# A change to a kernel

A Trainium2 kernel in raw Bass. Each change is traced through the code before it is run; then its result is given, and at the end why.

## The inputs

The reference program's inputs, by name, type and shape:

~~~text
x: float32 [8, 128, 256]
ctx_2048: float32 [8, 128, 256]
g_xattn: float32 [2]
g_ffn: float32 [2]
L0_xattn_ssm_kernel: float32 [16, 256]
L0_xattn_D: float32 [16]
L0_ffn_base_W: float32 [256, 256]
L0_ffn_router_W: float32 [32, 256]
L0_ffn_A: float32 [64, 256]
L0_ffn_B: float32 [256, 64]
L0_ffn_biases: float32 [64]
L1_xattn_wq: float32 [256, 256]
L1_xattn_bq: float32 [256]
L1_xattn_wkv: float32 [512, 256]
L1_xattn_bkv: float32 [512]
L1_xattn_wp: float32 [256, 256]
L1_xattn_bp: float32 [256]
L1_ffn_gate: float32 [8, 256]
L1_ffn_expert_bias: float32 [8]
L1_ffn_w1: float32 [8, 128, 256]
L1_ffn_w2: float32 [8, 256, 128]
L1_ffn_w3: float32 [8, 128, 256]
L1_ffn_shared_w1: float32 [128, 256]
L1_ffn_shared_w2: float32 [256, 128]
L1_ffn_shared_w3: float32 [128, 256]
~~~

## The kernel

This version passes the check below. Parts that the changes do not touch are left out, as marked.

~~~python
from contextlib import ExitStack
import concourse.bass as bass
from concourse import mybir
F32 = mybir.dt.float32
BF16 = mybir.dt.bfloat16
F16 = mybir.dt.float16
ALU = mybir.AluOpType
ACT = mybir.ActivationFunctionType
AX = mybir.AxisListType
P = 128
VW = 32
NB = 8
DM = 256
NH0, HD0 = 16, 8
NL = DM // P
NH1, HD1 = 16, 16
NR, RP, TOPK = 64, 2, 8
NE, HID = 8, 128
GT = 4
NG = NB // GT
EPS = 1e-5
QMAX = 127.0
SMIN = 1e-8
LORA = TOPK * 16.0 / TOPK
ROUND = 1.5 * 2.0 ** 23
HALF0 = 1536.0
ROUND_H = ROUND + 0x6600
GONE = -3.0e38
FULL = 3.0e38
NS = 14
RING = 6
XS = 8
BOTH = (3, 4, 5)
ROWS_AT = {1: (4, 5), 2: (6,), 3: (7,), 6: (8,), 7: (9,), 8: (10,), 9: (11, 12), 10: (13,), 11: (14,), 12: (15,)}
D_AT, BIAS_AT = 0, NH0
BV_AT = BIAS_AT + NR
BP_AT = BV_AT + DM
EB_AT = BP_AT + DM
G_AT = EB_AT + NE
ROWS = G_AT + 4
class Steps:
    def __init__(self, eng, sem):
        self.eng, self.sem, self.n = eng, sem, 0
    def mark(self, ins):
        ins.then_inc(self.sem, 1)
        self.n += 1
    def wait(self):
        self.eng.wait_ge(self.sem, self.n)
def build(nc, x, ctxr, kern, consts, rows, cols, wff, bt, wkv, wqp, gate, w1, w3, w2, sw1, sw3, sw2, out):
    with ExitStack() as ctx:
        def sb(name, shape, dt=F32):
            return ctx.enter_context(nc.sbuf_tensor(name, shape, dt))
        def sem(name):
            return ctx.enter_context(nc.semaphore(name))
        PS = ctx.enter_context(nc.psum_tensor("PS", [P, 8, 512], F32))
        X = sb("X", [P, NB, DM])
        CT = sb("CT", [P, NL, NB, P])
        T_R = sb("T_R", [P, NH0 * 2 * P])
# ... lines 59 to 61 left out
        WST = sb("WST", [P, 2, 2048])
        QT = sb("QT", [P, NL, NB, P])
        CON = sb("CON", [P, 2 * P + 2])
        ROW = sb("ROW", [P, ROWS])
        COL = sb("COL", [P, 4])
        WFF = sb("WFF", [P, NL, 352])
        BT = sb("BT", [NR, DM])
        WKV = sb("WKV", [P, NL, 2 * DM])
        WQP = sb("WQP", [P, 4, DM])
        IDB = sb("IDB", [P, P], BF16)
        IDH = sb("IDH", [P, P], F16)
        KP = sb("KP", [NH0, 384])
        lagged = nc.dram_tensor("lagged", [NH0, 384], F32).ap()
        TG = sb("TG", [P, 4])
        NMR = sb("NMR", [P, NB])
        MV = sb("MV", [P, NB, 2])
        ST6 = sb("ST6", [P, NB, 6])
        RS = sb("RS", [P, NB])
        LNV = sb("LNV", [P, NB])
        EPSC = sb("EPSC", [P, 1])
        HALFM = sb("HALFM", [P, 1])
        WS = sb("WS", [P, 4])
        WR = sb("WR", [P, 4])
        SWPB = sb("SWPB", [P, DM])
        BPG = sb("BPG", [P, DM])
        ONES = sb("ONES", [P, P])
        SM = sb("SM", [P, 512])
        I = CON[:, 0:P]
        T = T_R[:, :].rearrange("p (h c) -> p h c", h=NH0)
        J = CON[:, P:2 * P]
        KV = R1[:, 0:RING * 1024].rearrange("p (s c n) -> p s c n", s=RING, c=NL * NB)
        PR = R2[:, :].rearrange("p (c i h j) -> p c i h j", c=NL * NB, i=8, h=NH0)
        MASK = CON[:, 2 * P:2 * P + 2]
        def carve(region, at=0):
            at = [at]
            def take(n, dt=F32):
                a = at[0]
                words = n if dt is F32 else n // 2
                at[0] += words
                v = region[:, a:a + words]
                return v if dt is F32 else v.bitcast(dt)
            return take
        t = carve(T_R)
        FZ = t(2 * DM).rearrange("p (a d) -> p a d", a=2)
        FZT = t(2 * DM).rearrange("p (a k n) -> p a k n", a=2, k=NL)
        FE = t(2 * 32).rearrange("p (a n) -> p a n", a=2)
        FE1 = t(2 * 32).rearrange("p (a n) -> p a n", a=2)
        FS = t(2 * 32).rearrange("p (a n) -> p a n", a=2)
        FL = t(2 * NR).rearrange("p (a n) -> p a n", a=2)
        FR = t(2 * NR).rearrange("p (a n) -> p a n", a=2)
        FSP = t(2 * NR).rearrange("p (a n) -> p a n", a=2)
        FM8 = t(2 * 8).rearrange("p (a n) -> p a n", a=2)
        FSUM = t(2)
        FRS = t(2)
        FMG = t(2 * NR).rearrange("p (a n) -> p a n", a=2)
        FMT = t(2 * P).rearrange("p (a n) -> p a n", a=2)
        t = carve(R1)
        KT = t(NB * 2 * P).rearrange("p (c b m) -> p c b m", b=NB, c=2)
        V = t(NB * NH1 * VW).rearrange("p (b h d) -> p b h d", b=NB, h=NH1)
# ... lines 121 to 126 left out
        GW = t(NL * NE).rearrange("p (k n) -> p k n", k=NL)
        HST = t(512)
        XPB = t(NB * DM).rearrange("p (b d) -> p b d", b=NB)
        Z0 = XPB
        t = carve(R3)
        WQI = t(4 * DM, BF16).rearrange("p (w k n) -> p w k n", w=2, k=NL)
        WQT = t(4 * DM).rearrange("p (a n) -> p a n", a=4)
        WQB = t(4 * DM, BF16).rearrange("p (a n) -> p a n", a=4)
        DG = t(2 * P).rearrange("p (a n) -> p a n", a=2)
        t = carve(R2)
        AZ = t(2 * DM).rearrange("p (a d) -> p a d", a=2)
        AT_ = t(2 * DM).rearrange("p (a d) -> p a d", a=2)
        ATH = AT_[:, :, :].rearrange("p a d -> p (a d)").bitcast(F16).rearrange("p (a d w) -> p a d w", a=2, w=2)
        AQT = t(2 * DM, BF16).rearrange("p (a k n) -> p a k n", a=2, k=NL)
        AQH = t(2 * DM).rearrange("p (a c n) -> p a c n", a=2, c=2)
        O = t(2 * DM).rearrange("p (a d) -> p a d", a=2)
        OT_ = t(2 * DM).rearrange("p (a d) -> p a d", a=2)
        OTH = OT_[:, :, :].rearrange("p a d -> p (a d)").bitcast(F16).rearrange("p (a d w) -> p a d w", a=2, w=2)
        OQT = t(2 * DM, BF16).rearrange("p (a k n) -> p a k n", a=2, k=NL)
        KBD = t(2 * 4 * P).rearrange("p (a c s m) -> p a c s m", a=2, c=2, s=2)
        SS = t(2 * 16 * P).rearrange("p (a k m) -> p a k m", a=2, k=16)
        ET = t(2 * 16 * P).rearrange("p (a k n) -> p a k n", a=2, k=16)
# ... lines 149 to 151 left out
        Y = t(2 * DM).rearrange("p (a d) -> p a d", a=2)
        OTS = t(2 * 512).rearrange("p (a n) -> p a n", a=2)
        t = carve(R2)
        MX = QT[:, :, :, :].rearrange("p a b n -> p (a b n)").rearrange("p (b d) -> p b d", b=NB)
        s_at = carve(SS[:, :, :, :].rearrange("p a k m -> p (a k m)"))
        XB = s_at(XS * GT * DM, BF16).rearrange("p (a b d) -> p a b d", a=XS, b=GT)
        s_at = carve(ET[:, :, :, :].rearrange("p a k n -> p (a k n)"))
        XBT = s_at(XS * NL * 512, BF16).rearrange("p (a j k n) -> p a j k n", a=XS, j=GT, k=NL)
        t2 = carve(CT[:, :, :, :].rearrange("p a b n -> p (a b n)"))
        MZT = t2(NG * NL * 512).rearrange("p (g k n) -> p g k n", g=NG, k=NL)
        HS = t(2 * 512).rearrange("p (a n) -> p a n", a=2)
        HT = t(2 * 512, BF16).rearrange("p (a n) -> p a n", a=2)
        AM, AS, AR = SM[:, 0:8], SM[:, 8:16], SM[:, 16:24]
        OM, OS, OR = SM[:, 24:32], SM[:, 32:40], SM[:, 40:48]
        MX1 = SM[:, 48:48 + 32].rearrange("p (a k) -> p a k", a=2)
        RO = SM[:, 80:80 + 32].rearrange("p (a k) -> p a k", a=2)
        take = carve(SM, 112)
        GE, GE1, GS, GM = (take(GT * NE).rearrange("p (b n) -> p b n", b=GT) for _ in range(4))
        GR, GL = (take(GT * NS).rearrange("p (b n) -> p b n", b=GT) for _ in range(2))
        GG = take(NB * NE).rearrange("p (b n) -> p b n", b=NB)
        L = {n: sem("ld_" + n) for n in ("x0", "x1", "kern", "lag", "g", "ctx", "ctx1", "k0", "k1", "k2", "k3", "con", "row", "col", "wff", "bt", "wkv",
# ... lines 173 to 220 left out
        v_dg = sem("v_dg")
        a_ln, a_rs, a_z, a_zq = (sem(n) for n in (
            "a_ln",
            "a_rs",
            "a_z",
            "a_zq"))
        a_tr, a_zt, a_mm, a_q0, a_qt, a_q = (sem(n) for n in (
            "a_tr",
            "a_zt",
            "a_mm",
# ... lines 231 to 233 left out
        a_s0 = sem("a_s0")
        a_sa = sem("a_sa")
        a_s, a_mx, a_sub, a_et, a_ex, a_pv = (sem(n) for n in (
            "a_s",
            "a_mx",
            "a_sub",
            "a_et",
            "a_ex",
# ... lines 242 to 248 left out
            "o_mm",
            "o_y",
            "x3"))
        o_sc = sem("o_sc")
        a_zp = sem("a_zp")
        o_qp = sem("o_qp")
        y_d, x3_d = sem("y_d"), sem("x3_d")
        m_ln, m_rs, m_z, m_tr, m_zt, m_gl, m_ge, m_gt = (sem(n) for n in (
            "m_ln",
            "m_rs",
            "m_z",
            "m_tr",
            "m_zt",
# ... lines 262 to 275 left out
        PREP = 9
        NPR = 5
        PAIRS = 44
        FOLD0 = 2
        FOLD_H = 10
        FOLD1 = 4
        WARM = 26
        FRT = 8
        AZT = 4
        ONT = 5
        LATE = 3
        MGT = 2 * GT + 4
        block = ctx.enter_context(nc.Block())
        AB = NL * NB
        CTH = CT[:, :, :, :].rearrange("p a b n -> p (a b) n")
        QTH = QT[:, :, :, :].rearrange("p a b n -> p (a b) n")
        def q_bank(b):
            return PS[:, 4 + b // 2, DM * (b % 2):DM * (b % 2) + DM]
        def upper(eng, h, lo=0, hi=AB):
            k = CTH[:, lo:hi, HD0 * h:HD0 * h + HD0]
            return eng.tensor_tensor(KV[:, h % RING, lo:hi, 0:32].rearrange("p c (i j) -> p c i j", i=4),
                                     k[:, :, 0:4].unsqueeze(3).to_broadcast([P, hi - lo, 4, 8]),
                                     k.unsqueeze(2).to_broadcast([P, hi - lo, 4, 8]), ALU.mult)
        def middle(eng, h, lo=0, hi=AB):
            k = CTH[:, lo:hi, HD0 * h + 4:HD0 * h + 8]
            return eng.tensor_tensor(KV[:, h % RING, lo:hi, 32:40].rearrange("p c (i j) -> p c i j", i=2),
                                     k[:, :, 0:2].unsqueeze(3).to_broadcast([P, hi - lo, 2, 4]),
                                     k.unsqueeze(2).to_broadcast([P, hi - lo, 2, 4]), ALU.mult)
        def lower(eng, h, lo=0, hi=AB):
            k = CTH[:, lo:hi, HD0 * h + 6:HD0 * h + 8]
            return eng.tensor_tensor(KV[:, h % RING, lo:hi, 40:44].rearrange("p c (i j) -> p c i j", i=2),
                                     k.unsqueeze(3).to_broadcast([P, hi - lo, 2, 2]),
                                     k.unsqueeze(2).to_broadcast([P, hi - lo, 2, 2]), ALU.mult)
        def f_bank(b):
            return 5 if b == NB - 1 else 2 + b % 2
        def route_bank(b):
            return 5 if b == NB - 1 else 6 + b % 2
        def v_bank(b):
            return 5 if b < NB - 2 else 4
        def a_bank(b):
            return 4 if b < 2 else 6
        def o_bank(b):
            return 6 if b < NB - LATE else (b - NB + LATE) % 2
        def acc(g, j):
            return PS[:, ((0, 1), (6, 0))[g][j // 2], DM * (j % 2):DM * (j % 2) + DM]
        GE_AT = 4
        LOG = 512 - GT * NE
        TC = [0, 2, 4, 10, NH0]
        PLAIN = 2
        UNITS = NG * (NE + 1)
        HALF = DM
        def gates_done(g):
            return MGT * (g + 1) - g
        def roots(b):
            return b if b < GT else b - 1
        def expert(v):
            return v - v // (NE + 1) - 1
        def unit(u):
            return u + 1 + u // NE
        @block.sync
        def _(sp):
            def lags(n, src):
                lo, hi = TC[n], TC[n + 1]
                sp.dma_start(T[:, lo:hi, :], bass.AP(src.tensor, lo * 384, [[1, P], [384, hi - lo], [1, 2 * P]])
                             ).then_inc(L["k%d" % n], 16)
            def rows_in(n):
                sp.dma_start(X[:, GT * n:GT * n + GT, :], x[:, GT * n:GT * n + GT, :]).then_inc(L["x%d" % n], 16)
# ... lines 343 to 361 left out
            def store(b):
                sp.wait_ge(x4, b + 1)
                sp.dma_start(out[b], X[:, b, :]).then_inc(stored, 16)
# ... lines 365 to 379 left out
        def _(pool):
            nc.gpsimd.memset(ONES[:, :], 1.0).then_inc(ones_s, 1)
            nc.gpsimd.memset(HALFM[:, :], -0.5).then_inc(ones_s, 1)
            nc.gpsimd.memset(EPSC[:, :], EPS).then_inc(ones_s, 1)
            nc.gpsimd.memset(GL[:, :, :], FULL).then_inc(ones_s, 1)
            pool.wait_ge(L["kern"], 16)
            nc.gpsimd.tensor_tensor(KP[:, P - 1:P], KP[:, P - 1:P], KP[:, 383:384], ALU.add).then_inc(lag0, 1)
            pool.wait_ge(L["ctx"], 16)
            upper(nc.gpsimd, 1, 0, NB).then_inc(kv_p, 1)
            middle(nc.gpsimd, 1, 0, NB).then_inc(kv_p, 1)
            lower(nc.gpsimd, 1, 0, NB).then_inc(kv_p, 1)
            pool.wait_ge(L["ctx1"], 16)
            upper(nc.gpsimd, 1, NB, AB).then_inc(kv_p, 1)
            middle(nc.gpsimd, 1, NB, AB).then_inc(kv_p, 1)
            lower(nc.gpsimd, 1, NB, AB).then_inc(kv_p, 1)
            for h in range(2, NH0):
                if h >= RING:
                    pool.wait_ge(conv, h - RING + 1)
                if h == 3:
                    pool.wait_ge(nmr, 2)
                upper(nc.gpsimd, h).then_inc(kv_p, 1)
                middle(nc.gpsimd, h).then_inc(kv_p, 1)
                lower(nc.gpsimd, h).then_inc(kv_p, 1)
            def bias_values(b):
                pool.wait_ge(vev, min(b, NB - 2) + 1)
                v = V[:, b, :, 0:HD1]
                nc.gpsimd.tensor_tensor(v, v, ROW[:, BV_AT:BV_AT + DM].rearrange("p (h d) -> p h d", h=NH1), ALU.add
                                        ).then_inc(v_b, 1)
            def block_keys(b):
                if b == 0:
                    pool.wait_ge(kev, 2)
                if b == GT:
                    pool.wait_ge(kev, 2 * NG)
                if b == 2:
                    pool.wait_ge(a_s0, 2)
                elif b > 2:
                    pool.wait_ge(a_s, b - 2)
                for c in range(2):
                    nc.gpsimd.tensor_tensor(KBD[:, b % 2, c], KT[:, c, b, :].unsqueeze(1).to_broadcast([P, 2, P]),
                                            MASK.unsqueeze(2).to_broadcast([P, 2, P]), ALU.mult).then_inc(kbd, 1)
            def bias_rows(b):
                pool.wait_ge(x2, b + 1)
                nc.gpsimd.tensor_tensor(XPB[:, b, :], X[:, b, :], BPG[:, :], ALU.add).then_inc(xpb, 1)
            def rows(b):
                pool.wait_ge(a_rs, 2 * (b + 1))
                nc.gpsimd.tensor_scalar(NMR[:, b:b + 1], MV[:, b, 0:1], -1.0, None, ALU.mult).then_inc(a_zp, 1)
                pool.wait_ge(a_zq, b - 1)
                pool.wait_ge(a_zp, 2 * (b - GT) + 1)
                nc.gpsimd.tensor_scalar(AZ[:, b % 2, :], X[:, b, :], NMR[:, b:b + 1], RS[:, b:b + 1],
                                        ALU.add, ALU.mult).then_inc(a_zp, 1)
            def o_round(b):
                pool.wait_ge(o_n, ONT * (b + 1))
                if b >= 2:
                    pool.wait_ge(o_tr, b - 1)
                nc.gpsimd.tensor_scalar(OT_[:, b % 2, :], O[:, b % 2, :], OR[:, b:b + 1], ROUND_H,
                                        ALU.mult, ALU.add).then_inc(o_qp, 1)
            def finish(b):
                pool.wait_ge(o_y, b + 1)
                nc.gpsimd.tensor_tensor(Y[:, b % 2, :], Y[:, b % 2, :], SWPB[:, :], ALU.mult).then_inc(o_sc, 1)
                pool.wait_ge(o_sc, b + 1)
                nc.gpsimd.tensor_tensor(X[:, b, :], Y[:, b % 2, :], XPB[:, b, :], ALU.add).then_inc(x3, 1)
            def late_rstd(b):
                pool.wait_ge(m_ln, 2 * (b + 1))
                nc.gpsimd.tensor_scalar(LNV[:, b:b + 1], MV[:, b, 1:2], EPS, None, ALU.add).then_inc(m_rp, 1)
                pool.wait_ge(m_rp, 2 * roots(b) + 1)
                nc.gpsimd.tensor_tensor(RS[:, b:b + 1], LNV[:, b:b + 1], HALFM[:, 0:1], ALU.pow).then_inc(m_rp, 1)
            def expert_rows(u):
                g, e = divmod(u, NE)
                pool.wait_ge(m_gt, gates_done(g))
                if u == 0:
                    pool.wait_ge(a_et, 4 * NB)
                if u >= XS:
                    pool.wait_ge(e_td[u % XS], 16 * (u // XS))
                for j in range(2):
                    b = GT * g + j
                    nc.gpsimd.tensor_scalar(XB[:, u % XS, j, :], MX[:, b, :], GG[:, b, e:e + 1], 1.0,
                                            ALU.mult, ALU.mult).then_inc(e_xb, 1)
            def fold_sums(b, lo, hi):
                pool.wait_ge(prod, NPR * hi)
                pair = PR[:, :, :, :, :].rearrange("p (a b) i h j -> p b a i (h j)", a=NL)[:, b]
                at = slice(HD0 * lo, HD0 * hi)
                nc.gpsimd.tensor_tensor(pair[:, :, 0:4, at], pair[:, :, 0:4, at], pair[:, :, 4:8, at], ALU.add
                                        ).then_inc(fold, 1)
            def fold_again(b):
                pool.wait_ge(fold, NB - FOLD0 + b - FOLD0 + 1)
                pair = PR[:, :, :, :, :].rearrange("p (a b) i h j -> p b a i (h j)", a=NL)[:, b]
                nc.gpsimd.tensor_tensor(pair[:, :, 0:2], pair[:, :, 0:2], pair[:, :, 2:4], ALU.add
                                        ).then_inc(fold_more, 1)
            for b in range(FOLD0, NB):
                fold_sums(b, 0, FOLD_H)
            for b in range(FOLD0, NB):
# ... lines 471 to 473 left out
                if b == FOLD0 + 3:
                    pool.wait_ge(conv, NH0)
                    nc.gpsimd.memset(V[:, :, :, 16:17], 1.0).then_inc(v_ones, 1)
                    nc.gpsimd.memset(V[:, :, :, 17:VW], 0.0).then_inc(v_ones, 1)
            fold_again(FOLD1)
            fold_again(FOLD1 + 1)
# ... lines 480 to 499 left out
                    rows(b + 1)
                if b >= 6:
                    finish(b - 6)
                bias_rows(b)
                if b >= 4:
                    o_round(b - 4)
            for b in (1, 2):
                late_rstd(b)
                finish(b + 1)
                o_round(b + 3)
            finish(NB - LATE - 1)
            late_rstd(GT)
            expert_rows(0)
# ... lines 513 to 522 left out
        def _(act):
# ... lines 524 to 530 left out
            def rstd(sem_in, count, lo, hi, done, base):
                act.wait_ge(sem_in, count)
                nc.scalar.activation(LNV[:, lo:hi], MV[:, lo:hi, 1:2].rearrange("p a b -> p (a b)"), ACT.Ln,
                                     bias=EPSC[:, 0:1]).then_inc(done, 1)
                act.wait_ge(done, base + 1)
                nc.scalar.activation(RS[:, lo:hi], LNV[:, lo:hi], ACT.Exp, scale=-0.5).then_inc(done, 1)
# ... lines 537 to 575 left out
            def keys_out(u):
                g, c = divmod(u, 2)
                act.wait_ge(ktr, u + 1)
                nc.scalar.activation(KT[:, c, GT * g:GT * g + GT, :],
                                     PS[:, 4, :].rearrange("p (b m) -> p b m", b=GT),
                                     ACT.Identity, bias=COL[:, 2 + c:3 + c]).then_inc(kev, 1)
            def values_out(b):
                if b == 0:
                    act.wait_ge(v_ones, 2)
                act.wait_ge(vtr, b + 1)
                if b == NB - 2:
                    nc.scalar.copy(V[:, b:NB, :, 0:HD1],
                                   PS[:, v_bank(b), :].rearrange("p (b h d) -> p b h d", b=2, h=NH1)).then_inc(vev, 1)
                    return
                nc.scalar.copy(V[:, b, :, 0:HD1], PS[:, v_bank(b), 0:DM].rearrange("p (h d) -> p h d", h=NH1)
                               ).then_inc(vev, 1)
            def f_rstd(b):
                rstd(f_ln, 2 * (b + 1), b, b + 1, f_rs, 2 * b)
            def f_evac(b):
                act.wait_ge(f_tr, b + 1)
                nc.scalar.copy(FZT[:, b % 2, :, :],
                               PS[:, f_bank(b), 0:DM].rearrange("p (k n) -> p k n", k=NL)
                               ).then_inc(f_zt, 1)
            def f_exp(b):
                act.wait_ge(f_mm, b + 1)
                nc.scalar.activation(FE[:, b % 2, :], PS[:, route_bank(b), 0:32], ACT.Exp, scale=-1.0
                                     ).then_inc(f_ex, 1)
            def f_mev(b):
                act.wait_ge(f_mt, b + 1)
                nc.scalar.activation(FMT[0:NR, b % 2, :], PS[0:NR, f_bank(b), 0:P], ACT.Copy, scale=LORA
                                     ).then_inc(f_me, 1)
            def a_rstd(b):
                rstd(a_ln, 2 * (b + 1), b, b + 1, a_rs, 2 * b)
            def a_zq_(b):
                act.wait_ge(a_z, AZT * (b + 1) - max(0, b + 1 - GT))
                if b >= 2:
                    act.wait_ge(a_tr, b - 1)
                nc.scalar.activation(AT_[:, b % 2, :], AZ[:, b % 2, :], ACT.Copy, bias=ROUND_H, scale=AR[:, b:b + 1]
                                     ).then_inc(a_zq, 1)
            def a_zt_(b):
                act.wait_ge(a_tr, b + 1)
                nc.scalar.activation(AQT[:, b % 2, :, :],
                                     PS[:, a_bank(b), 0:P].bitcast(F16).rearrange("p (k n) -> p k n", k=NL),
                                     ACT.Copy, bias=-HALF0).then_inc(a_zt, 1)
            def a_q0_(b):
                act.wait_ge(a_mm, b + 1)
                nc.scalar.activation(Q0[:, b % 2, :], PS[:, a_bank(b), P:P + DM], ACT.Copy, scale=AS[:, b:b + 1]
                                     ).then_inc(a_q0, 1)
            def a_q_(b):
                act.wait_ge(a_qt, b + 1)
                for c in range(2):
                    nc.scalar.activation(AQH[:, b % 2, c, :], PS[:, a_bank(b), P * c:P * c + P], ACT.Identity,
                                         bias=COL[:, c:c + 1], scale=WS[:, c:c + 1]).then_inc(a_q, 1)
            def a_last_subtract(b):
                act.wait_ge(a_mx, 2 * b + 2)
                if b >= 2:
                    act.wait_ge(a_et, 4 * (b - 1))
                for j in range(4):
                    h = 12 + j
                    nc.scalar.activation(SS[:, b % 2, h, :], PS[:, 3, P * j:P * j + P], ACT.Identity,
                                         bias=MX1[:, b % 2, h:h + 1]).then_inc(a_sa, 1)
            def a_exp(b, k):
                act.wait_ge(a_et, 4 * b + k + 1)
                nc.scalar.activation(ET[:, b % 2, 4 * k:4 * k + 4, :],
                                     PS[:, 4 + k % 2, :].rearrange("p (h n) -> p h n", h=4), ACT.Exp
                                     ).then_inc(a_ex, 1)
            def o_pe_(b):
                act.wait_ge(a_pv, b + 1)
                nc.scalar.copy(OTS[:, b % 2, :], PS[:, 7, :]).then_inc(o_pe, 1)
            def o_q_(b):
                act.wait_ge(o_n, ONT * (b + 1))
                if b >= 2:
                    act.wait_ge(o_tr, b - 1)
                nc.scalar.activation(OT_[:, b % 2, :], O[:, b % 2, :], ACT.Copy, bias=ROUND_H, scale=OR[:, b:b + 1]
                                     ).then_inc(o_q, 1)
            def o_y_(b):
                act.wait_ge(o_mm, b + 1)
                if b >= 2:
                    act.wait_ge(x3, b - 1)
                nc.scalar.activation(Y[:, b % 2, :], PS[:, o_bank(b), P:P + DM], ACT.Copy, scale=OS[:, b:b + 1]
                                     ).then_inc(o_y, 1)
            def o_ev_(b):
                act.wait_ge(o_tr, b + 1)
                nc.scalar.activation(OQT[:, b % 2, :, :],
                                     PS[:, o_bank(b), 0:P].bitcast(F16).rearrange("p (k n) -> p k n", k=NL),
                                     ACT.Copy, bias=-HALF0).then_inc(o_ev, 1)
            def m_rstd(b):
                rstd(m_ln, 2 * (b + 1), b, b + 1, m_rs, 0)
            def m_zt_(b):
                act.wait_ge(m_tr, b + 1)
                nc.scalar.copy(MZT[:, b // GT, :, P * (b % GT):P * (b % GT) + P],
                               PS[:, 6, 0:DM].rearrange("p (k n) -> p k n", k=NL)).then_inc(m_zt, 1)
            def m_ge_(g):
                act.wait_ge(m_gl, g + 1)
                if g >= 1:
                    act.wait_ge(m_gt, gates_done(g - 1))
                logits = PS[:, 6, LOG:LOG + GT * NE].rearrange("p (b n) -> p b n", b=GT)
                if g == 0:
                    nc.scalar.activation(GE[:, :, :], logits, ACT.Exp, scale=-1.0).then_inc(m_ge, 1)
                else:
                    nc.scalar.activation(GE[:, :, :], logits, ACT.Tanh, scale=0.5).then_inc(m_ge, 1)
            for s in range(NB + 3):
# ... lines 678 to 702 left out
                if 5 <= s <= 6:
                    a_zq_(s - 5)
                if s == NB:
                    a_zq_(2)
            a_rstd(3)
            a_rstd(4)
            for s in range(NB):
                if s + 2 < NB:
                    a_zt_(s + 2)
                if s == 0:
                    a_last_subtract(0)
                    values_out(NB - 2)
                if s >= 1:
                    a_exp(s - 1, 0)
                if s + 2 < NB:
                    a_q0_(s + 2)
                if s >= 1:
                    a_exp(s - 1, 1)
                if s >= 1:
                    a_last_subtract(s)
                if s + 2 < NB:
                    a_q_(s + 2)
                if 1 <= s < NB - 4:
                    a_rstd(s + 4)
                if s >= 1:
                    a_exp(s - 1, 2)
                    a_exp(s - 1, 3)
                if s >= 3:
                    o_ev_(s - 3)
                if s + 3 < NB:
                    a_zq_(s + 3)
                if s == NB - 1:
                    m_rstd(NB - 5)
                if s >= 3:
                    o_y_(s - 3)
                if s >= 1:
                    o_pe_(s - 1)
# ... lines 740 to 754 left out
            def silu(v):
                act.wait_ge(e_h, 2 * v + 1)
                if v >= 2:
                    act.wait_ge(e_ht, v - 1)
                nc.scalar.activation(HS[:, v % 2, :], PS[:, 2 + 2 * (v % 2), :], ACT.Silu).then_inc(e_si, 1)
# ... lines 760 to 793 left out
        def _(dve):
            V_ = nc.vector
            st = Steps(dve, ln0)
            def toeplitz(h):
                if h in TC:
                    dve.wait_ge(L["k%d" % TC.index(h)], 16)
                V_.scalar_tensor_tensor(T[:, h, 0:P], J, ROW[:, D_AT + h:D_AT + h + 1], T[:, h, 0:P],
                                        ALU.mult, ALU.add).then_inc(toep, 1)
            def q_out(b):
                dve.wait_ge(qtr, b + 2 - b % 2)
                V_.tensor_scalar(QT[:, :, b, :], q_bank(b).rearrange("p (a n) -> p a n", a=NL),
                                 TG[:, 0:1], None, ALU.mult).then_inc(qt, 1)
            def units_of(h):
# ... lines 807 to 811 left out
                C = PS[:, at:at + 2, :].rearrange("p a (b c) -> p (a b) c", b=NB)
                q = QTH[:, :, HD0 * h:HD0 * h + HD0]
                CU = C[:, :, 0:32].rearrange("p c (i j) -> p c i j", i=4)
                CM = C[:, :, 32:40].rearrange("p c (i j) -> p c i j", i=2)
# ... lines 816 to 826 left out
            def stats(n):
                dve.wait_ge(L["x%d" % n], 16)
                for b in range(GT * n, GT * n + GT):
                    st.mark(V_.bn_stats(ST6[:, b, :], X[:, b, :]))
                st.wait()
                for b in range(GT * n, GT * n + GT):
                    st.mark(V_.bn_aggr(MV[:, b, :], ST6[:, b, :]))
            def shifts(n):
                dve.wait_ge(rstd0, 2 * n + 2)
                half = slice(GT * n, GT * n + GT)
                V_.scalar_tensor_tensor(NMR[:, half], MV[:, half, 0:1].rearrange("p a b -> p (a b)"), -1.0,
                                        RS[:, half], ALU.mult, ALU.mult).then_inc(nmr, 1)
# ... lines 839 to 865 left out
            def scales(c):
                pr.wait()
                pr.mark(V_.tensor_scalar(WS[:, c:c + 1], WR[:, c:c + 1], 1.0 / QMAX, SMIN, ALU.mult, ALU.max))
                pr.wait()
                pr.mark(V_.reciprocal(WR[:, c:c + 1], WS[:, c:c + 1]))
# ... lines 871 to 879 left out
            def f_x1(b):
                dve.wait_ge(isum, b + 1)
                V_.tensor_tensor(X[:, b, :], X[:, b, :], PS[:, b % 2, 0:DM], ALU.add).then_inc(x1, 1)
            def f_stats(b, k):
                if k == 0:
                    dve.wait_ge(x1, b + 1)
                    s_ln.mark(V_.bn_stats(ST6[:, b, :], X[:, b, :]))
                else:
                    s_ln.wait()
                    s_ln.mark(V_.bn_aggr(MV[:, b, :], ST6[:, b, :]))
            def f_rows(b):
                dve.wait_ge(f_rs, 2 * (b + 1))
                if b >= 2:
                    dve.wait_ge(f_tr, b - 1)
                V_.tensor_scalar(FZ[:, b % 2, :], X[:, b, :], MV[:, b, 0:1], RS[:, b:b + 1], ALU.subtract, ALU.mult
                                 ).then_inc(f_z, 1)
# ... lines 896 to 921 left out
            def f_out(b):
                dve.wait_ge(f_lo, b + 1)
                V_.scalar_tensor_tensor(X[:, b, :], PS[:, 6 + b % 2, 96:352], TG[:, 2:3], X[:, b, :], ALU.mult,
                                        ALU.add).then_inc(x2, 1)
            s_al, s_az, s_on = Steps(dve, a_ln), Steps(dve, a_z), Steps(dve, o_n)
            def a_stats(b, k):
                if k == 0:
                    dve.wait_ge(x2, b + 1)
                    s_al.mark(V_.bn_stats(ST6[:, b, :], X[:, b, :]))
                else:
                    s_al.wait()
                    s_al.mark(V_.bn_aggr(MV[:, b, :], ST6[:, b, :]))
            def a_quant(b, k):
# ... lines 935 to 938 left out
                elif k == 0:
                    dve.wait_ge(a_rs, 2 * (b + 1))
                    if b >= 2:
                        dve.wait_ge(a_zq, b - 1)
                    s.mark(V_.tensor_scalar(AZ[:, a, :], X[:, b, :], MV[:, b, 0:1], RS[:, b:b + 1],
                                            ALU.subtract, ALU.mult))
                elif k == 1:
                    if b >= GT:
                        dve.wait_ge(a_zp, 2 * (b - GT + 1))
                    s.mark(V_.tensor_reduce(AM[:, b:b + 1], AZ[:, a, :], AX.X, ALU.max, apply_absolute_value=True))
                elif k == 2:
                    s.mark(V_.tensor_scalar(AS[:, b:b + 1], AM[:, b:b + 1], 1.0 / QMAX, SMIN, ALU.mult, ALU.max))
                else:
                    s.mark(V_.reciprocal(AR[:, b:b + 1], AS[:, b:b + 1]))
            S4 = PS[:, 0:4, :].rearrange("p g (k m) -> p (g k) m", k=4)
            def a_max(b, c):
                if b == 0:
                    dve.wait_ge(a_s0, c + 1)
                else:
                    dve.wait_ge(a_s, b)
                V_.tensor_reduce(MX1[:, b % 2, 8 * c:8 * c + 8], S4[:, 8 * c:8 * c + 8, :], AX.X, ALU.max, negate=True
                                 ).then_inc(a_mx, 1)
            def a_subtract(b, c):
                a, ks = b % 2, slice(8 * c, (8, 12)[c])
                dve.wait_ge(a_mx, 2 * b + c + 1)
                if b >= 2:
                    dve.wait_ge(a_et, 4 * (b - 2) + 2 * c + 2)
                n = (8, 4)[c]
                V_.tensor_tensor(SS[:, a, ks, :], S4[:, ks, :], MX1[:, a, ks].unsqueeze(2).to_broadcast([P, n, P]),
                                 ALU.add).then_inc(a_sub, 1)
            def o_norm(b, k):
                a, s = b % 2, s_on
                o = PS[:, 7, :].rearrange("p (h d) -> p h d", h=NH1)
                s.wait()
                if k == 0:
                    dve.wait_ge(o_nt, b + 1)
                    s.mark(V_.reciprocal(RO[:, a, :], o[:, :, 16:17].rearrange("p h d -> p (h d)")))
                elif k == 1:
                    if b >= 2:
                        dve.wait_ge(o_qp, b - 1)
                    s.mark(V_.tensor_tensor(O[:, a, :].rearrange("p (h d) -> p h d", h=NH1), o[:, :, 0:16],
                                            RO[:, a, :].unsqueeze(2).to_broadcast([P, NH1, HD1]), ALU.mult))
                elif k == 2:
                    s.mark(V_.tensor_reduce(OM[:, b:b + 1], O[:, a, :], AX.X, ALU.max, apply_absolute_value=True))
                elif k == 3:
                    s.mark(V_.tensor_scalar(OS[:, b:b + 1], OM[:, b:b + 1], 1.0 / QMAX, SMIN, ALU.mult, ALU.max))
                else:
                    s.mark(V_.reciprocal(OR[:, b:b + 1], OS[:, b:b + 1]))
            s_ml, s_mg = Steps(dve, m_ln), Steps(dve, m_gt)
            def m_stats(b, k):
                if k == 0:
                    if b < NB - LATE:
                        dve.wait_ge(x3, b + 1)
                    else:
                        dve.wait_ge(x3_d, b - (NB - LATE) + 1)
                    s_ml.mark(V_.bn_stats(ST6[:, b, :], X[:, b, :]))
                else:
                    s_ml.wait()
                    s_ml.mark(V_.bn_aggr(MV[:, b, :], ST6[:, b, :]))
            def m_rows(b):
                if b == GT - 1:
                    dve.wait_ge(m_rs, 2)
                else:
                    dve.wait_ge(m_rp, 2 * (roots(b) + 1))
                V_.tensor_scalar(MX[:, b, :], X[:, b, :], MV[:, b, 0:1], RS[:, b:b + 1], ALU.subtract, ALU.mult
                                 ).then_inc(m_z, 1)
# ... lines 1005 to 1111 left out
            def scaled(b):
                dve.wait_ge(o_mm, b + 1)
                if b < NB - 1:
                    dve.wait_ge(x3, b - 1)
                else:
                    dve.wait_ge(x3_d, 1)
                V_.scalar_tensor_tensor(Y[:, b % 2, :], PS[:, o_bank(b), P:P + DM], OS[:, b:b + 1], SWPB[:, :],
                                        ALU.mult, ALU.mult).then_inc(y_d, 1)
            def finish(b):
                dve.wait_ge(xpb, b + 1)
                dve.wait_ge(y_d, b - (NB - LATE) + 1)
                V_.tensor_tensor(X[:, b, :], Y[:, b % 2, :], XPB[:, b, :], ALU.add).then_inc(x3_d, 1)
            def third_rows(u):
                g, e = divmod(u, NE)
                b = GT * g + 2
                dve.wait_ge(m_gt, gates_done(g))
                if u == 0:
                    dve.wait_ge(a_et, 4 * NB)
                if u >= XS:
                    dve.wait_ge(e_td[u % XS], 16 * (u // XS))
                V_.tensor_scalar(XB[:, u % XS, 2, :], MX[:, b, :], GG[:, b, e:e + 1], 1.0, ALU.mult, ALU.mult
                                 ).then_inc(e_xd, 1)
            def product(v):
                dve.wait_ge(e_h, 2 * v + 2)
                dve.wait_ge(e_si, v + 1)
                if v >= 2:
                    dve.wait_ge(e_acc, v - 1)
                dst = HT[:, v % 2, :] if v % (NE + 1) >= 1 else HST
                V_.tensor_tensor(dst, HS[:, v % 2, :], PS[:, 3 + 2 * (v % 2), :], ALU.mult).then_inc(e_ht, 1)
# ... lines 1141 to 1176 left out
            for v in range(2, UNITS):
# ... lines 1178 to 1204 left out
                if v == NE + 1:
                    g = 0
                    dve.wait_ge(e_acc, NE + 1)
                    for j in range(GT):
                        b = GT * g + j
                        V_.scalar_tensor_tensor(X[:, b, :], acc(g, j),
                                                TG[:, 3:4], X[:, b, :], ALU.mult, ALU.add).then_inc(x4, 1)
        @block.tensor
        def _(pe):
            M = nc.tensor.matmul
            TR = nc.tensor.transpose
            def warm():
                M(PS[:, 3, 0:P], ONES[:, :], ONES[:, :], start=True, stop=True)
            def q_transposes(bs):
                for b in bs:
                    pe.wait_ge(z0, b + 1)
                    for a in range(NL):
                        ins = TR(q_bank(b)[:, P * a:P * a + P], Z0[:, b, P * a:P * a + P], I)
                    ins.then_inc(qtr, 1)
                    if b < GT:
                        warm()
# ... lines 1226 to 1256 left out
            def keys(u, k):
                g, c = divmod(u, 2)
                if k == 0:
                    if u >= 1:
                        pe.wait_ge(kev, u)
                    else:
                        pe.wait_ge(prod, NPR * NH0)
                ins = M(PS[:, 4, :], WKV[:, k, P * c:P * c + P],
                        CT[:, k, GT * g:GT * g + GT, :], start=(k == 0), stop=(k == NL - 1))
                if k == NL - 1:
                    ins.then_inc(ktr, 1)
            def values(b, k):
                if k == 0 and 1 <= b < NB - 2:
                    pe.wait_ge(vev, b)
                if k == 0 and b == NB - 2:
                    pe.wait_ge(a_q, 4)
                at = DM if b == NB - 1 else 0
                ins = M(PS[:, v_bank(b), at:at + DM], CT[:, k, b, :], WKV[:, k, DM:2 * DM], start=(k == 0), stop=(k == NL - 1))
                if k == NL - 1 and b != NB - 2:
                    ins.then_inc(vtr, 1)
# ... lines 1277 to 1307 left out
            def f_transpose(b):
                pe.wait_ge(f_z, b + 1)
                if 2 <= b < NB - 1:
                    pe.wait_ge(f_me, b - 1)
                if b == NB - 1:
                    pe.wait_ge(vev, NB - 2)
                for k in range(NL):
                    ins = TR(PS[:, f_bank(b), P * k:P * k + P], FZ[:, b % 2, P * k:P * k + P], I)
                ins.then_inc(f_tr, 1)
# ... lines 1317 to 1334 left out
            def f_base(b):
                pe.wait_ge(x2, b - 1)
                for k in range(NL):
                    M(PS[:, 6 + b % 2, 96:352], FZT[:, b % 2, k, :], WFF[:, k, 96:352],
                      start=(k == 0), stop=(k == NL - 1))
            def f_mid_t(b):
                pe.wait_ge(f_rt, FRT * (b + 1))
                TR(PS[0:NR, f_bank(b), 0:P], FMG[:, b % 2, :], I).then_inc(f_mt, 1)
            def f_lora(b):
                pe.wait_ge(f_me, b + 1)
                M(PS[:, 6 + b % 2, 96:352], FMT[0:NR, b % 2, :], BT[:, :], start=False, stop=True,
                  skip_group_check=True).then_inc(f_lo, 1)
            pe.wait_ge(L["wff"], 16)
            pe.wait_ge(L["bt"], 16)
            def chain_free(s):
                if s >= 6:
                    pe.wait_ge(m_zt, s - 5)
                elif s >= 4:
                    pe.wait_ge(o_y, s - 3)
                elif s >= 1:
                    pe.wait_ge(a_q, 2 * (s + 2))
                elif s == 0:
                    pe.wait_ge(x2, NB - 1)
                elif s == -1:
                    pe.wait_ge(a_q, 2)
                else:
                    pe.wait_ge(kev, 2 * NG)
            def a_transpose(b):
                pe.wait_ge(a_zq, b + 1)
                chain_free(b - 2)
                for k in range(NL):
                    at = 64 * k
                    ins = TR(PS[:, a_bank(b), at:at + 64].bitcast(F16), ATH[:, b % 2, P * k:P * k + P, 0], IDH[:, :])
                ins.then_inc(a_tr, 1)
            def a_project(b):
                pe.wait_ge(a_zt, b + 1)
                for k in range(NL):
                    ins = M(PS[:, a_bank(b), P:P + DM], AQT[:, b % 2, k, :], WQI[:, 0, k, :], start=(k == 0),
                            stop=(k == NL - 1))
                ins.then_inc(a_mm, 1)
            def a_q_transpose(b):
                pe.wait_ge(a_q0, b + 1)
                for c in range(2):
                    ins = TR(PS[:, a_bank(b), P * c:P * c + P], Q0[:, b % 2, P * c:P * c + P], I)
                ins.then_inc(a_qt, 1)
            def first_scores(half):
                pe.wait_ge(a_q, 2)
                pe.wait_ge(kbd, 2)
                pe.wait_ge(x1, NB)
                if half == 1:
                    pe.wait_ge(f_me, NB - 1)
                for c in range(2):
                    for r in (2 * half, 2 * half + 1):
                        rows = slice(VW * r, VW * r + VW)
                        ins = M(PS[:, r, 2 * P * c:2 * P * c + 2 * P], AQH[rows, 0, c, :],
                                KBD[rows, 0, c].rearrange("p s m -> p (s m)"), start=True, stop=True)
                ins.then_inc(a_s0, 1)
            def a_scores(b):
                pe.wait_ge(a_q, 2 * (b + 1))
                pe.wait_ge(kbd, 2 * (b + 1))
                pe.wait_ge(a_sub, 2 * b)
                pe.wait_ge(a_sa, 4 * b)
                for c in range(2):
                    for r in range(4):
                        rows = slice(VW * r, VW * r + VW)
                        ins = M(PS[:, r, 2 * P * c:2 * P * c + 2 * P], AQH[rows, b % 2, c, :],
                                KBD[rows, b % 2, c].rearrange("p s m -> p (s m)"), start=True, stop=True)
                ins.then_inc(a_s, 1)
            def a_turn(b, k):
                if k < 3:
                    pe.wait_ge(a_sub, 2 * b + k // 2 + 1)
                else:
                    pe.wait_ge(a_sa, 4 * (b + 1))
                if b == 0:
                    pe.wait_ge(*((vev, NB - 1), (f_me, NB))[k % 2])
                if 4 * b + k >= 2:
                    pe.wait_ge(a_ex, 4 * b + k - 1)
                for h in range(4):
                    ins = TR(PS[:, 4 + k % 2, P * h:P * h + P], SS[:, b % 2, 4 * k + h, :], I)
                ins.then_inc(a_et, 1)
            def place(h):
                return 4 * (h % 8 // 2) + 2 * (h // 8) + h % 2
            def a_values(b, k):
                if b >= 1 and k == 0:
                    pe.wait_ge(o_n, ONT * (b - 1) + 2)
                elif k == 0:
                    pe.wait_ge(x2, NB)
                pe.wait_ge(a_ex, 4 * b + 2 * (k % 2) + 2)
                pe.wait_ge(v_b, b + 1)
                for n in range(4):
                    ins = M(PS[VW * n:VW * n + VW, 7, P * k:P * k + P], V[:, b, 4 * k + n, :],
                            ET[:, b % 2, place(4 * k + n), :], start=True, stop=True)
                if k == 3:
                    ins.then_inc(a_pv, 1)
            def o_rows(b):
                pe.wait_ge(o_pe, b + 1)
                for k in range(4):
                    ins = TR(PS[:, 7, P * k:P * k + P], OTS[:, b % 2, P * k:P * k + P], I)
                ins.then_inc(o_nt, 1)
            def o_transpose(b):
# ... lines 1435 to 1442 left out
                elif b < NB - 1:
                    pe.wait_ge(a_sub, 2 * NB - 1)
                else:
                    pe.wait_ge(y_d, 1)
# ... lines 1447 to 1450 left out
            def o_project(b):
                pe.wait_ge(o_ev, b + 1)
                for k in range(NL):
                    ins = M(PS[:, o_bank(b), P:P + DM], OQT[:, b % 2, k, :], WQI[:, 1, k, :], start=(k == 0),
                            stop=(k == NL - 1))
                ins.then_inc(o_mm, 1)
# ... lines 1457 to 1494 left out
            def m_transpose(b):
                pe.wait_ge(m_z, b + 1)
                if b < NB - 5:
                    pe.wait_ge(o_y, b + 3)
                elif b == GT:
                    pe.wait_ge(m_ge, 1)
                else:
                    pe.wait_ge(m_zt, b)
                for k in range(NL):
                    ins = TR(PS[:, 6, P * k:P * k + P], MX[:, b, P * k:P * k + P], I)
                ins.then_inc(m_tr, 1)
            def m_logits(g, lo, hi):
                if g == 0:
                    pe.wait_ge(L["gate"], 16)
                pe.wait_ge(m_zt, GT * g + hi)
                for j in range(lo, hi):
                    for k in range(NL):
                        at = LOG + NE * j
                        ins = M(PS[:, 6, at:at + NE], MZT[:, g, k, P * j:P * j + P], GW[:, k, :],
                                start=(k == 0), stop=(k == NL - 1))
                if hi == GT:
                    ins.then_inc(m_gl, 1)
            for s in range(NB):
                if s >= 1:
                    a_turn(s - 1, 0)
                if s + 2 < NB:
                    a_transpose(s + 2)
# ... lines 1522 to 1530 left out
                if s >= 1:
                    a_turn(s - 1, 1)
                if s + 2 < NB:
                    a_q_transpose(s + 2)
                if s >= 1:
                    a_turn(s - 1, 2)
                    a_turn(s - 1, 3)
                if s >= 1 and s + 1 < NB:
                    a_scores(s + 1)
                if s == NB - 1:
                    m_logits(0, 0, 2)
                if s >= 3:
                    o_transpose(s - 3)
                if s >= 1:
                    a_values(s - 1, 0)
                    a_values(s - 1, 2)
# ... lines 1547 to 1553 left out
            def e_hidden(v, n):
                g, e = divmod(v, NE + 1)
                if e >= 1 and n == 0:
                    pe.wait_ge(e_td[expert(v) % XS], 16 * (expert(v) // XS + 1))
                if v >= 2:
                    pe.wait_ge((e_si, e_ht)[n], v - 1)
                elif n == 0 and v == 0:
                    pe.wait_ge(a_sub, 2 * NB)
                    pe.wait_ge(a_sa, 4 * NB)
                elif n == 0:
                    pe.wait_ge(a_ex, 4 * NB)
                w, sw = ((W1, SW1), (W3, SW3))[n]
                for k in range(NL):
                    lhs = w[:, k, e - 1, :] if e >= 1 else sw[:, k, :]
                    rhs = XBT[:, expert(v) % XS, :, k, :] if e >= 1 else MZT[:, g, k, :]
# ... lines 1569 to 1592 left out
            for name in ("sw1", "sw3", "sw2"):
                pe.wait_ge(L[name], 16)
            a_turn(NB - 1, 0)
            a_turn(NB - 1, 1)
            o_rows(NB - 2)
            m_transpose(NB - 5)
# ... lines 1599 to 1627 left out
_OUT = ((8, 128, 256), "float32")
def kernel(**inputs):
# ... lines 1630 to 1632 left out
    def chunks(w):
        return np.ascontiguousarray(w.reshape(-1, P, w.shape[-1]).transpose(1, 0, 2))
# ... lines 1635 to 1665 left out
    args = [nc.dram_tensor(k, v.shape, mybir.dt.from_np(v.dtype), kind="ExternalInput").ap() for k, v in a.items()]
    y = nc.dram_tensor("y", _OUT[0], F32, kind="ExternalOutput").ap()
# ... lines 1668 to 1671 left out
~~~

## The check

Each version is built for the chip and then run in the instruction-level simulator with its race detector on. The run must end, and the outputs must be finite and agree with the reference within bounds. A version can fail by a data race, a semaphore race, a deadlock, NaN or inf, wrong values, a read of memory that it has not written, or a refusal by the build. The simulator fills memory that was never written with NaN and refuses most reads of bytes that still belong to an earlier tile.

## Change 1, to the kernel above

~~~diff
--- before.py
+++ after.py
@@ -252,6 +252,7 @@
         o_sc = sem("o_sc")
         a_zp = sem("a_zp")
         o_qp = sem("o_qp")
+        a_zqp = sem("a_zqp")
         y_d, x3_d = sem("y_d"), sem("x3_d")
         m_ln, m_rs, m_z, m_tr, m_zt, m_gl, m_ge, m_gt = (sem(n) for n in (
             "m_ln",
@@ -285,6 +286,8 @@
         ONT = 5
         LATE = 3
         MGT = 2 * GT + 4
+        SUB = 10
+        NSA = NH1 - SUB
         block = ctx.enter_context(nc.Block())
         AB = NL * NB
         CTH = CT[:, :, :, :].rearrange("p a b n -> p (a b) n")
@@ -423,10 +426,18 @@
             def rows(b):
                 pool.wait_ge(a_rs, 2 * (b + 1))
                 nc.gpsimd.tensor_scalar(NMR[:, b:b + 1], MV[:, b, 0:1], -1.0, None, ALU.mult).then_inc(a_zp, 1)
-                pool.wait_ge(a_zq, b - 1)
+                if b < GT + 2:
+                    pool.wait_ge(a_zq, b - 1)
+                else:
+                    pool.wait_ge(a_zqp, b - GT - 1)
                 pool.wait_ge(a_zp, 2 * (b - GT) + 1)
                 nc.gpsimd.tensor_scalar(AZ[:, b % 2, :], X[:, b, :], NMR[:, b:b + 1], RS[:, b:b + 1],
                                         ALU.add, ALU.mult).then_inc(a_zp, 1)
+            def a_round(b):
+                pool.wait_ge(a_z, AZT * (b + 1) - (b + 1 - GT))
+                pool.wait_ge(a_tr, b - 1)
+                nc.gpsimd.tensor_scalar(AT_[:, b % 2, :], AZ[:, b % 2, :], AR[:, b:b + 1], ROUND_H,
+                                        ALU.mult, ALU.add).then_inc(a_zqp, 1)
             def o_round(b):
                 pool.wait_ge(o_n, ONT * (b + 1))
                 if b >= 2:
@@ -503,6 +514,8 @@
                 bias_rows(b)
                 if b >= 4:
                     o_round(b - 4)
+                if 3 <= b < NB - 1:
+                    a_round(b + 1)
             for b in (1, 2):
                 late_rstd(b)
                 finish(b + 1)
@@ -607,7 +620,7 @@
             def a_rstd(b):
                 rstd(a_ln, 2 * (b + 1), b, b + 1, a_rs, 2 * b)
             def a_zq_(b):
-                act.wait_ge(a_z, AZT * (b + 1) - max(0, b + 1 - GT))
+                act.wait_ge(a_z, AZT * (b + 1))
                 if b >= 2:
                     act.wait_ge(a_tr, b - 1)
                 nc.scalar.activation(AT_[:, b % 2, :], AZ[:, b % 2, :], ACT.Copy, bias=ROUND_H, scale=AR[:, b:b + 1]
@@ -630,9 +643,9 @@
                 act.wait_ge(a_mx, 2 * b + 2)
                 if b >= 2:
                     act.wait_ge(a_et, 4 * (b - 1))
-                for j in range(4):
-                    h = 12 + j
-                    nc.scalar.activation(SS[:, b % 2, h, :], PS[:, 3, P * j:P * j + P], ACT.Identity,
+                for h in range(SUB, NH1):
+                    j = h % 4
+                    nc.scalar.activation(SS[:, b % 2, h, :], PS[:, h // 4, P * j:P * j + P], ACT.Identity,
                                          bias=MX1[:, b % 2, h:h + 1]).then_inc(a_sa, 1)
             def a_exp(b, k):
                 act.wait_ge(a_et, 4 * b + k + 1)
@@ -714,12 +727,11 @@
                     values_out(NB - 2)
                 if s >= 1:
                     a_exp(s - 1, 0)
+                    a_last_subtract(s)
                 if s + 2 < NB:
                     a_q0_(s + 2)
                 if s >= 1:
                     a_exp(s - 1, 1)
-                if s >= 1:
-                    a_last_subtract(s)
                 if s + 2 < NB:
                     a_q_(s + 2)
                 if 1 <= s < NB - 4:
@@ -729,8 +741,8 @@
                     a_exp(s - 1, 3)
                 if s >= 3:
                     o_ev_(s - 3)
-                if s + 3 < NB:
-                    a_zq_(s + 3)
+                if s == 0:
+                    a_zq_(GT - 1)
                 if s == NB - 1:
                     m_rstd(NB - 5)
                 if s >= 3:
@@ -959,11 +971,11 @@
                 V_.tensor_reduce(MX1[:, b % 2, 8 * c:8 * c + 8], S4[:, 8 * c:8 * c + 8, :], AX.X, ALU.max, negate=True
                                  ).then_inc(a_mx, 1)
             def a_subtract(b, c):
-                a, ks = b % 2, slice(8 * c, (8, 12)[c])
+                a, ks = b % 2, slice(8 * c, (8, SUB)[c])
                 dve.wait_ge(a_mx, 2 * b + c + 1)
                 if b >= 2:
                     dve.wait_ge(a_et, 4 * (b - 2) + 2 * c + 2)
-                n = (8, 4)[c]
+                n = (8, SUB - 8)[c]
                 V_.tensor_tensor(SS[:, a, ks, :], S4[:, ks, :], MX1[:, a, ks].unsqueeze(2).to_broadcast([P, n, P]),
                                  ALU.add).then_inc(a_sub, 1)
             def o_norm(b, k):
@@ -1360,7 +1372,10 @@
                 else:
                     pe.wait_ge(kev, 2 * NG)
             def a_transpose(b):
-                pe.wait_ge(a_zq, b + 1)
+                if b < GT:
+                    pe.wait_ge(a_zq, b + 1)
+                else:
+                    pe.wait_ge(a_zqp, b - GT + 1)
                 chain_free(b - 2)
                 for k in range(NL):
                     at = 64 * k
@@ -1393,7 +1408,7 @@
                 pe.wait_ge(a_q, 2 * (b + 1))
                 pe.wait_ge(kbd, 2 * (b + 1))
                 pe.wait_ge(a_sub, 2 * b)
-                pe.wait_ge(a_sa, 4 * b)
+                pe.wait_ge(a_sa, NSA * b)
                 for c in range(2):
                     for r in range(4):
                         rows = slice(VW * r, VW * r + VW)
@@ -1403,8 +1418,8 @@
             def a_turn(b, k):
                 if k < 3:
                     pe.wait_ge(a_sub, 2 * b + k // 2 + 1)
-                else:
-                    pe.wait_ge(a_sa, 4 * (b + 1))
+                if k >= 2:
+                    pe.wait_ge(a_sa, NSA * b + (NSA - 4, NSA)[k - 2])
                 if b == 0:
                     pe.wait_ge(*((vev, NB - 1), (f_me, NB))[k % 2])
                 if 4 * b + k >= 2:
@@ -1534,9 +1549,10 @@
                     a_q_transpose(s + 2)
                 if s >= 1:
                     a_turn(s - 1, 2)
-                    a_turn(s - 1, 3)
                 if s >= 1 and s + 1 < NB:
                     a_scores(s + 1)
+                if s >= 1:
+                    a_turn(s - 1, 3)
                 if s == NB - 1:
                     m_logits(0, 0, 2)
                 if s >= 3:
@@ -1559,7 +1575,7 @@
                     pe.wait_ge((e_si, e_ht)[n], v - 1)
                 elif n == 0 and v == 0:
                     pe.wait_ge(a_sub, 2 * NB)
-                    pe.wait_ge(a_sa, 4 * NB)
+                    pe.wait_ge(a_sa, NSA * NB)
                 elif n == 0:
                     pe.wait_ge(a_ex, 4 * NB)
                 w, sw = ((W1, SW1), (W3, SW3))[n]
~~~

### Trace

1. The diff, hunk by hunk.
 - New semaphore `a_zqp`; constants `SUB = 10`, `NSA = 6`.
 - Pool `rows(b)`: the guard on AZ[b%2] becomes `a_zqp` from b = 6.
 - Pool `a_round(b)`: AZ to AT_ with AR and ROUND_H, called as `a_round(b + 1)` for b = 3..6.
 - ACT `a_zq_`: simpler count; now called only for b up to 3.
 - ACT `a_last_subtract`: heads 10..15 instead of 12..15, from banks 2 and 3; moved ahead of `a_q0_`.
 - DVE `a_subtract(b, 1)`: heads 8..9 instead of 8..11.
 - PE: `a_transpose` waits on `a_zqp` from b = 4; `a_scores`, `a_turn` and `e_hidden` use NSA; `a_turn(s - 1, 3)` moves behind `a_scores(s + 1)`.

2. Does `a_round` see finished inputs? Its wait is `a_z >= AZT * (b + 1) - (b + 1 - GT)`: 19 for b = 4, 22 for 5, 28 for 7. Blocks 0..3 give 16 marks, and later ones three each (reduce, scale, reciprocal), since Pool writes their AZ. At 19, AR[4] is done and AZ[0] was written earlier on Pool, with `a_zp` awaited by the DVE reduce. `a_quant` is partly left out, but its printed arms for reduce, scale and reciprocal match the old count. Closed.

3. Is AT_ free? `a_tr >= b - 1` means transpose b-2 has completed: for b = 4, a_tr = 3 covers blocks 0..2. That transpose itself followed the ACT or Pool write of the slot. For AZ, `rows(4)` and `rows(5)` wait for a_zq 3 and 4, the ACT rounds of blocks 2 and 3. `rows(6)` waits for a_zqp 1 (round 4) and `rows(7)` for 2 (round 5). ACT still supplies four `a_zq` increments: `a_zq_(0..2)` before its loop and `a_zq_(GT - 1)` at s = 0. Each reuse has its reader counted.

4. Is the Pool operation legal and equivalent? Both tensors are fp32 in SBUF, AR is a per-partition scalar, and the form is that of `o_round`. No PSUM operand appears. ACT's affine has a single rounding; a separately rounded multiply could move only a value near a tie by one step. The transpose reads the low F16 half under the same ROUND_H encoding.

5. Can Pool's new blocking wait close a cycle? `a_round(4)` sits at Pool trip 3 and needs DVE's quantization of block 4 plus `a_transpose(2)`, which is PE trip 0. PE first needs it at trip 2. `a_round(5)` follows `o_round(0)` at trip 4; that needs normalization 0, built from PE trips 1 and 2, while `a_transpose(5)` is at trip 3. Last, `a_round(7)` follows `finish(0)` and `o_round(2)`. `finish(0)` uses trip 3's projection; `o_round(2)` needs `a_values(2)` from trip 3 and `o_rows(2)`. Consumer `a_transpose(7)` is trip 5. `rows(6)` at Pool trip 5 needs round 4 from trip 3. Parts of the Pool and DVE loops are left out, so their exact interleaving is not guessed at; no printed edge runs backwards.

6. Does moving `a_last_subtract(s)` before `a_q0_(s + 2)` hang? It needs `a_mx >= 2s + 2`, hence `a_scores(s)`, issued at PE trip s-1. For s >= 2 it also needs a_et = 4(s-1), complete by `a_turn(s-2,3)` at trip s-1. PE's `a_q_transpose(s+2)` now waits indirectly for that DVE maximum. Could DVE be held by `o_norm(s-2)` first? `o_rows(s-2)` is not printed between `a_q_transpose` and `a_values`. If it is earlier in the trip, it precedes the new wait. If later, it follows `a_scores(s+1)`, which already required DVE's subtraction of block s. Neither placement makes a new cycle.

7. Does moving the fourth turn hang? `a_scores(s+1)` needs a_sub = 2(s+1) and a_sa = 6(s+1). At s = 1 these are 4 and 12. ACT reaches `a_last_subtract(1)` after only `a_exp(0,0)`, and its a_et wait applies only from b = 2. At s = 2 it waits for a_et 4, issued at trip 1. `a_turn(s-1,3)` itself needs `a_exp(s-1,1)`, which precedes `a_q_`. At s = 7 there are no new scores. Closed by these counts.

8. Are turns given complete heads? k = 2 covers heads 8..11 and waits for a_sub = 2b+2 and a_sa = 6b+2: b = 0 gives 2, exactly heads 10 and 11. k = 3 waits for 6b+6, heads 12..15; at b = 7 that is 48. `e_hidden` waits for 48 before reusing bank 2. SS reuse on ACT waits for all turns of b-2; MX1 reuse passes through `a_scores` and its a_sa wait. The moved turn keeps `a_ex >= 4b + 2`, protecting bank 5.

9. Is bank 2 shared? Head 10 is `PS[:, 2, 256:384]` and head 11 is `PS[:, 2, 384:512]`, read by ACT. DVE's `a_subtract(b, 1)` reads columns 0..255 of that bank. Both need `a_mx = 2b + 2`; no semaphore orders one after the other. The Trainium skill's PSUM page warns that simultaneous ScalarE and VectorE reads of one bank and quadrant collide even at disjoint columns, returning wrong data on hardware. So this is a real hardware hazard.

10. Must it become a reported conflict here? Both accesses are reads, and their columns are disjoint. Neither can change the other's value by ordinary memory ordering. ACT begins with heads 10 and 11, two 128-column reads, while DVE, if `a_subtract(b,0)` comes first, is on eight heads in banks 0 and 1. That can separate them in time, but a late ACT removes the separation. The DVE call order is left out. Writers are ordered: `a_scores(b+1)` waits for both readers. The unresolved point is whether the detector counts a read against a read as a bank conflict.

11. Weighing: counts, slot reuse and moved waits close, with no printed cycle. The riskiest access is ACT's read of bank 2. Against a subsequent write it is closed by `pe.wait_ge(a_sa, NSA * b)` with `a_sub`, but against DVE's read nothing closes it. With no unordered write or stale value found, a pass is narrowly forecast; a bank-conflict report, B, is the close alternative.

Verdict before the run: it passes the check (chance of passing: 57 in 100).

### Result

The version failed with a data race.

~~~text
PsumBankConflict: PSUM bank conflict (core 0): Activation READ(PS) and the earlier DVE READ(PS) both use PSUM bank 2, partitions 0-31, and nothing orders them: the earlier instruction is DVE instruction #251 and engine Activation is only synchronized with DVE instructions through #249.
Prior Instruction I-1498 : DVE TensorTensor wait:S[a_mx]>=2 out=[dt.float32@R2_set+5120:[[16384, 128], [1, 256]]] in=[dt.float32@PS_set+1024:[[4096, 128], [1, 256]], dt.float32@SM_set+56:[[512, 128], [1, 2], [0, 128]]] op=AluOpType.add  update:S[a_sub]++1
Current Instruction I-696 : ACT Activation wait:S[a_mx]>=2 out=[dt.float32@R2_set+5376:[[16384, 128], [1, 128]]] in=[dt.float32@PS_set+1280:[[4096, 128], [1, 128]], dt.float32@SM_set+58:[[512, 128], [1, 1]], 1, 0] func=ActivationFunctionType.Identity  update:S[a_sa]++1
~~~

## Trying a fix

Step 9 found it. The prior DVE TensorTensor is a_subtract(0, 1), columns 0 to 255 of bank 2; the Activation is head 10 at PS+1024 bytes further on, PS_set+1280. ACT's a_mx>=2 reaches DVE only through #249, short of #251. ACT must also wait on a_sub.

~~~diff
--- before.py
+++ after.py
@@ -642,4 +642,5 @@
             def a_last_subtract(b):
                 act.wait_ge(a_mx, 2 * b + 2)
+                act.wait_ge(a_sub, 2 * b + 2)
                 if b >= 2:
                     act.wait_ge(a_et, 4 * (b - 1))
~~~

Count 2b+2 on a_sub covers both DVE subtractions of block b, so ACT reads bank 2 afterwards; a_scores(b+1) still waits for both readers. The new risk is a cycle, if DVE needs later ACT work between its maximum and a_subtract(b, 1). Printed waits there name a_mx and turns of block b-2, issued a trip earlier; the left-out DVE order keeps some doubt. A hidden second conflict is also possible, but a pass is likelier. Chance of passing: 82 in 100.

The patched version passed the check.

The run confirms that the added `a_sub` wait ends the report and brings no deadlock under this check; the patched version was not run on a chip. It cures the fault but over-orders: heads 12 to 15 lie in bank 3, which `a_subtract` does not read, yet they too wait for both subtractions, so that overlap is given up. The forecast's doubt about a cycle rested on left-out lines.

## Why change 1 failed

The rule, in the message and the Trainium skill's PSUM page, is that two engines need an order on one bank and quadrant, even for two reads of disjoint columns. Before the change DVE subtracted heads 8 to 11, all of bank 2, and ACT heads 12 to 15, all of bank 3, so no bank was split. A chip could give wrong results if the two reads overlap in time: that page reports PSUM_COLLISION and wrong data.

The trace in hindsight. Step 9 reached the cause and cited the rule. Step 10 then talked it down: it argued that "Both accesses are reads, and their columns are disjoint" and left open whether a read against a read counts. The page cited in step 9 counts it expressly, and the check runs with a race detector. That the checker might follow ordinary memory ordering was never supported.

Step 10 also weighed timing and the DVE call order, and granted that a late ACT removes the separation. Neither supplies an order: no printed wait in `a_last_subtract` of the failing version names `a_sub`. Step 11 repeated that "nothing closes it" and still forecast a pass.

Step 6 has a smaller slip: `a_scores(s)` "at PE trip s-1" is not shown for s = 1, since the printed guard `s >= 1` excludes trip 0 and the call for block 1 is left out. Step 7 says that ACT reaches `a_last_subtract(1)` "after only `a_exp(0,0)`", but `a_zt_(3)` comes before both in that trip; it needs `a_transpose(3)`, which PE issues before `a_scores(2)`, so the conclusion stands. The counts 19, 22, 28, 12 and 48 in the trace recount correctly.

To carry over. When a change moves PSUM accesses from one engine to another, map each engine's new range to banks and 32-partition quadrants; if two engines share a bank and quadrant, look for the waits that order the two instructions, even when both only read disjoint columns.
